# A change to a kernel

A Trainium2 kernel in raw Bass. Each change is traced through the code before it is run; then its result is given, and at the end why.

## The inputs

From the reference program:

~~~python
kernel_name = 'mk_metaformer_d1_conv_nhwc512_r4_fe1062'
_drawn_inputs = setup_inputs
def setup_inputs(seed: int=0):
    np.random.seed(seed)
    _w = jnp.asarray
    def _rec_inputs():
        import jax
        import jax.numpy as jnp
        _gk = jax.random.key(seed)
        x = -0.000125 + 0.9999 * jax.random.normal(jax.random.fold_in(_gk, 1), (16, 16, 16, 128), jnp.float32)
        return x
    x = _rec_inputs()
    def _L0_conv_setup():
        import jax, jax.numpy as jnp
        import numpy as np
        B, H, W, C = (16, 16, 16, 128)
        DIM, VDIM = (64, 64)
        key = jax.random.key(seed)
        ks = jax.random.split(key, 5)
        s = 0.02
        return {'x': jax.random.normal(ks[0], (B, H, W, C), jnp.float32), 'Wq': jax.random.normal(ks[1], (C, DIM), jnp.float32) * s, 'bq': jnp.zeros((DIM,), jnp.float32), 'Wk': jax.random.normal(ks[2], (C, VDIM), jnp.float32) * s, 'bk': jnp.zeros((VDIM,), jnp.float32), 'Wv': jax.random.normal(ks[3], (C, VDIM), jnp.float32) * s, 'bv': jnp.zeros((VDIM,), jnp.float32), 'Wr': jax.random.normal(ks[4], (DIM, C), jnp.float32) * s, 'br': jnp.zeros((C,), jnp.float32)}
    _L0_conv_all = _L0_conv_setup()
    _L0_conv_in = {k: v for k, v in _L0_conv_all.items() if k in ('Wq', 'bq', 'Wk', 'bk', 'Wv', 'bv', 'Wr', 'br')}
    del _L0_conv_all
    def _L0_ffn_setup():
        import jax, jax.numpy as jnp
        import numpy as np
        NUM_EXPERTS = 8
        TOP_K = 2
        key = jax.random.key(seed)
        ks = jax.random.split(key, 6)
        B, S, D, F, E = (2, 512, 128, 384, NUM_EXPERTS)
        scale = 0.02
        return {'x': jax.random.normal(ks[0], (B, S, D), dtype=jnp.float32), 'Wg': jax.random.normal(ks[1], (D, E), dtype=jnp.float32) * scale, 'W1': jax.random.normal(ks[2], (E, D, F), dtype=jnp.float32) * scale, 'W2': jax.random.normal(ks[3], (E, F, D), dtype=jnp.float32) * scale, 'W3': jax.random.normal(ks[4], (E, D, F), dtype=jnp.float32) * scale, 'b3': jax.random.normal(ks[5], (E, F), dtype=jnp.float32) * scale}
    _L0_ffn_all = _L0_ffn_setup()
    _L0_ffn_in = {k: v for k, v in _L0_ffn_all.items() if k in ('Wg', 'W1', 'W2', 'W3', 'b3')}
    del _L0_ffn_all
    return {'x': x, 'L0_conv_Wq': _L0_conv_in['Wq'], 'L0_conv_bq': _L0_conv_in['bq'], 'L0_conv_Wk': _L0_conv_in['Wk'], 'L0_conv_bk': _L0_conv_in['bk'], 'L0_conv_Wv': _L0_conv_in['Wv'], 'L0_conv_bv': _L0_conv_in['bv'], 'L0_conv_Wr': _L0_conv_in['Wr'], 'L0_conv_br': _L0_conv_in['br'], 'L0_ffn_Wg': _L0_ffn_in['Wg'], 'L0_ffn_W1': _L0_ffn_in['W1'], 'L0_ffn_W2': _L0_ffn_in['W2'], 'L0_ffn_W3': _L0_ffn_in['W3'], 'L0_ffn_b3': _L0_ffn_in['b3']}
def setup_inputs(seed=0):
    import zlib
    import numpy as np
    out = dict(_drawn_inputs(seed))
    spreads = {'L0_conv_bq': (0.0, 0.8),
     'L0_conv_bk': (0.0, 0.8),
     'L0_conv_bv': (0.0, 0.8),
     'L0_conv_br': (0.0, 0.1)}
    factors = {'L0_conv_Wq': 8.0,
     'L0_conv_Wk': 8.0,
     'L0_conv_Wv': 8.0,
     'L0_conv_Wr': 8.0,
     'L0_ffn_Wg': 8.0,
     'L0_ffn_W1': 7.884,
     'L0_ffn_W2': 7.832,
     'L0_ffn_W3': 7.863,
     'L0_ffn_b3': 8.0}
    for name, (base, spread) in spreads.items():
        noise = np.random.default_rng([zlib.crc32(name.encode()), seed]).standard_normal(out[name].shape)
        drawn = base * np.exp(spread * noise) if base else spread * noise
        out[name] = jnp.asarray(drawn.astype(out[name].dtype))
    for name, factor in factors.items():
        out[name] = (out[name] * factor).astype(out[name].dtype)
    return out
~~~

## The kernel

This version passes the check below. Parts that the changes do not touch are left out, as marked.

~~~python
from contextlib import ExitStack
import concourse.bass as bass
from concourse import mybir
F32 = mybir.dt.float32
F32R = mybir.dt.float32r
BF16 = mybir.dt.bfloat16
I32 = mybir.dt.int32
U32 = mybir.dt.uint32
ALU = mybir.AluOpType
ACT = mybir.ActivationFunctionType
AX = mybir.AxisListType
P = 128
LN_C_EPS = 1e-6
LN_T_EPS = 1e-5
def ds(start, size):
    return slice(start, start + size) if isinstance(start, int) else bass.ds(start, size)
class Step:
    def __init__(self, pair, offset):
        self.pair, self.offset = pair, offset
        self.par = offset % 2
        self.half = pair + offset // 2
        self.n = pair * 2 + offset
    def shift(self, k):
        return Step(self.pair, self.offset + k)
class Slot:
    def __init__(self, rnd, offset, ring, tiles):
        self.rnd, self.offset, self.size, self.tiles = rnd, offset, ring, tiles
        self.n = rnd * ring + offset
        self.par = offset % 2
        self.ring = offset % ring
        self.round = rnd + offset // ring
    def shift(self, k):
        return Slot(self.rnd, self.offset + k, self.size, self.tiles)
    def has(self, k):
        return not isinstance(self.n, int) or 0 <= self.n + k < self.tiles
def build(nc, x, Wq, bq, Wk, bk, Wv, bv, Wr, br, Wg, W1, W2, W3, b3, out):
    B, H, W, C = x.shape
    TOK = B * H * W
    NT = TOK // P
    DIM = Wq.shape[1]
    VDIM = Wk.shape[1]
    E, _, F = W1.shape
    TPU = 4
    NU = NT // TPU
    IMG = H * W
    K = 2
    KF = F // P
    REGION = TOK + P
    NS = (K * TOK + E * (P - 1)) // P
    SPARE = NS - K * TOK // P
    LOOPED = NU - 4
    ROW = P + 2
    RING = 8
    LAST_RING = 4
    DEST, WEIGHT = P, P + 1
# ... lines 56 to 61 left out
    with ExitStack() as ctx:
        def sb(name, shape, dt=F32):
            return ctx.enter_context(nc.sbuf_tensor(name, shape, dt))
        def sem(name):
            return ctx.enter_context(nc.semaphore(name))
        bank = [ctx.enter_context(nc.psum_tensor(f"bank{i}", [P, 512], F32)) for i in range(8)]
        ident = sb("ident", [P, P])
        earlier = sb("earlier", [P, P], BF16)
        all_ones = sb("all_ones", [P, P], BF16)
# ... lines 71 to 86 left out
        wqr = sb("wqr", [P, C])
        bq_wide = sb("bq_wide", [DIM, P])
        bqr = sb("bqr", [P, C])
        wg = sb("wg", [P, E])
# ... lines 91 to 97 stand in the diff
        mean_var = sb("mean_var", [P, 2, TPU, 2])
        var_eps = sb("var_eps", [P, 2, TPU])
        power = sb("power", [P, 2, TPU])
        rstd = sb("rstd", [P, 2, TPU])
        shift = sb("shift", [P, 2, TPU])
# ... lines 103 to 120 left out
        member = sb("member", [P, TPU, E], BF16)
# ... lines 122 to 127 left out
        place = sb("place", [P, TPU, E])
# ... lines 129 to 145 left out
        before_last = sb("before_last", [1, RING], I32)
        ring_tiles = sb("ring_tiles", [1, RING], I32)
        first_half = sb("first_half", [1, RING], I32)
        xs = [sb(f"xs{i}", [P, ROW]) for i in range(RING)]
# ... lines 150 to 156 stand in the diff
        w_flat = w_all[:].rearrange("p e j f -> p (e j f)")
# ... lines 158 to 165 stand in the diff
        small_in = sem("small_in")
        b3_in = sem("b3_in")
# ... lines 168 to 173 stand in the diff
        wqr_sb = sem("wqr_sb")
        x_in = [sem(f"x_in{i}") for i in range(2)]
        rstd_ready = sem("rstd_ready")
        shift_ready = sem("shift_ready")
# ... lines 178 to 185 left out
        pk_ps = sem("pk_ps")
        pk_sb = sem("pk_sb")
# ... lines 188 to 216 left out
        waited_pool = sem("waited_pool")
# ... lines 218 to 220 left out
        table_ready = sem("table_ready")
# ... lines 222 to 224 left out
        xs_in = [sem(f"xs_in{i}") for i in range(RING)]
        xst_ps = sem("xst_ps")
        xs_hi_ready = sem("xs_hi_ready")
        xs_lo_ready = sem("xs_lo_ready")
# ... lines 229 to 248 stand in the diff
        def at_least(eng, semaphore, value):
            if not (isinstance(value, int) and value <= 0):
                eng.wait_ge(semaphore, value)
        def wait_in_front(eng, own, *waits):
            for semaphore, value in waits:
                eng.wait_ge(semaphore, value)
            eng.sem_inc(own, 1)
        def exists(u):
            return not isinstance(u.n, int) or 0 <= u.n < NU
        def mean_var_read(n):
            return [] if isinstance(n, int) and n <= 0 else [(rstd_ready, n), (shift_ready, n)]
        def wait_norms(eng, m):
            if exists(m.shift(-1)):
                eng.wait_ge(xn_ready, m.n)
            else:
                at_least(eng, tn_ready, m.n - 3)
        def run_units(eng, iteration, first=2):
            for i in range(-2, first):
                iteration(Step(0, i))
            with eng.Fori(1, 1 + LOOPED // 2) as q:
                iteration(Step(q, first - 2))
# ... lines 270 to 276 stand in the diff
            for o in range(RING):
                step(Slot(0, o, RING, NS))
# ... lines 279 to 285 stand in the diff
            ahead = min(RING, NS - s.n) if isinstance(s.n, int) else RING
            _, values = nc.values_load_multi_w_load_instructions(
                slot_expert[0:1, ds(s.n - back, back + ahead)], engines=(engine,), min_val=0, max_val=E - 1,
                skip_runtime_bounds_check_because="VectorE clamps slot_expert to 0 .. E-1 when it writes it")
            for i, value in enumerate(values):
                experts[s.offset - back + i] = value
        @block.sync
        def _(sp):
            def load_x(u):
                at_least(sp, x_in[u.par], u.half * 16)
                sp.dma_start(x_all[:, ds(u.n * TPU, TPU), :].rearrange("p (b s) c -> p b (s c)", s=2),
                             x_tok[:, ds(u.n * 2, 2), :]).then_inc(x_in[u.par], 16)
            load_x(Step(0, 0))
            for dst, src in ((wkv[:, 0:VDIM], Wk), (wkv[:, VDIM:P], Wv),
                             (bkv[0:VDIM, :], bk.unsqueeze(1)), (bkv[VDIM:P, :], bv.unsqueeze(1))):
# ... lines 301 to 306 stand in the diff
                sp.dma_start(w_all[:, :, 2, k * C:(k + 1) * C],
                             W2[:, k * P:(k + 1) * P, :].rearrange("e p d -> p e d")).then_inc(expert_in, 16)
# ... lines 309 to 316 stand in the diff
                sp.dma_start(sorted_rows[first:first + P, :], pad_rows[:, E + i, :]).then_inc(pads_in, 16)
            def free_rows(u):
                sp.wait_ge(scattered[u.par], u.half * (16 * SCATTERS) + 16 * SCATTERS)
                sp.sem_inc(rows_free, 1)
            sp.sem_inc(rows_free, 2)
# ... lines 322 to 324 left out
            sp.wait_ge(count_ready, 1)
            for e in range(E):
                n_rows = sp.value_load(count_i[0:1, e:e + 1], min_val=0, max_val=TOK)
                sp.dma_start(sorted_rows[ds(n_rows + e * REGION, P), :], pad_rows[:, e, :]).then_inc(pads_in, 16)
            sp.wait_ge(table_ready, 1)
            def load_rows(q, b):
# ... lines 331 to 333 left out
                if isinstance(s, int) and s == 0:
                    sp.wait_ge(pads_in, 16 * (E + SPARE))
                    for i in range(2):
                        sp.wait_ge(scattered[i], 16 * SCATTERS * (NU // 2))
                sp.dma_start(xs[b][:], sorted_rows[ds(first, P), :]).then_inc(xs_in[b], 16)
# ... lines 339 to 365 left out
        def _(pe):
# ... lines 367 to 373 left out
            def transpose_xn(u):
                pe.wait_ge(xn_ready, u.n + 1)
                at_least(pe, xnt_sb, u.n)
                for t in range(TPU):
                    last = nc.tensor.transpose(bank[0][:, t * P:(t + 1) * P], xn[u.par][:, t, :], ident[:])
# ... lines 379 to 383 left out
            def transpose_probs(u):
                wait_in_front(pe, waited_pe, (probs_ready, u.n + 1), *([(pk_sb, u.n)] if exists(u.shift(-1)) else []))
                for t in range(TPU):
                    last = nc.tensor.transpose(bank[2][:, t * VDIM:(t + 1) * VDIM],
# ... lines 388 to 390 left out
            def weigh_tokens(u):
                pe.wait_ge(pk_sb, u.n + 1)
                at_least(pe, mix_sb, u.n)
                for m in range(2):
                    for s in range(2):
                        last = nc.tensor.matmul(bank[3][:, m * VDIM:(m + 1) * VDIM], xn[u.par][:, 2 * m + s, :],
                                                pk[:, 2 * m + s, :], start=(s == 0), stop=(s == 1))
                last.then_inc(xk_ps, 1)
            def mix_channels(u):
                pe.wait_ge(xk_sb, u.n + 1)
                at_least(pe, wqr_sb, 2)
                for m in range(2):
                    last = nc.tensor.matmul(bank[3][VDIM:P, P + m * C:P + (m + 1) * C],
                                            xk[:, m * VDIM:(m + 1) * VDIM], wqr[:], start=True, stop=True)
                last.then_inc(mix_ps, 1)
            def attend(u):
                pe.wait_ge(mix_sb, u.n + 1)
                at_least(pe, x1_ready, u.n)
                for t in range(TPU):
                    m, s = t // 2, t % 2
                    o = bank[4][:, t * C:(t + 1) * C]
                    last = nc.tensor.matmul(o, probs[u.par][VDIM:P, m, s * P:(s + 1) * P],
                                            mix[VDIM:P, m * C:(m + 1) * C], start=True, stop=True)
                last.then_inc(attn_ps, 1)
            def transpose_tn(u):
                pe.wait_ge(tn_ready, u.n + 1)
                at_least(pe, tnt_sb, u.n)
                for t in range(TPU):
                    last = nc.tensor.transpose(bank[5][:, t * P:(t + 1) * P], row_buf[u.par][:, t, 0, 0:C], ident[:])
                last.then_inc(tnt_ps, 1)
            def route(u):
                pe.wait_ge(tnt_sb, u.n + 1)
                at_least(pe, rows_ready, u.n)
                for t in range(TPU):
                    last = nc.tensor.matmul(bank[6][:, t * E:(t + 1) * E], tn_t[:, t * P:(t + 1) * P], wg[:],
                                            start=True, stop=True)
# ... lines 427 to 436 stand in the diff
                    last = nc.tensor.matmul(o[:, (t + 1) * E:TPU * E].rearrange("p (t e) -> p t e", e=E), all_ones[:],
# ... lines 438 to 475 stand in the diff
            pe.wait_ge(pool_consts, POOL_CONSTS)
            pe.wait_ge(kv_in, 16 * 4)
            run_units(pe, iteration)
            rank(Step(0, NU - 1))
            pe.wait_ge(rows_ready, NU)
# ... lines 481 to 487 stand in the diff
                nc.tensor.transpose(bank[0][:, 0:P], xs[s.ring][:, 0:P], ident[:]).then_inc(xst_ps, 1)
            def up(s, e):
                if not s.has(1):
                    pe.wait_ge(xs_lo_ready, s.n + 1)
                for j in range(2):
# ... lines 493 to 496 left out
                    nc.tensor.matmul(o, xs_hi[s.par][:], w[1], start=False, stop=True).then_inc((h_ps, g_ps)[j], 1)
            def transpose_act(s):
                pe.wait_ge(act_ready, s.n + 1)
                for k in range(KF):
                    last = nc.tensor.transpose(bank[5 + s.par][:, k * P:(k + 1) * P],
                                               act_rows[s.par][:, k * P:(k + 1) * P], ident[:])
                last.then_inc(actt_ps, 1)
            def down(s, e):
                pe.wait_ge(act_lo_ready, s.n + 1)
                at_least(pe, y_sb, s.n)
                for k in range(KF):
# ... lines 508 to 510 left out
                    last = nc.tensor.matmul(bank[7][:, 0:C], act_lo[s.par][:, k * P:(k + 1) * P], w[:, 0:C],
# ... lines 512 to 514 left out
            def step(s):
# ... lines 516 to 527 left out
        def _(act):
# ... lines 529 to 537 left out
            def normalise_x(u):
                act.wait_ge(shift_ready, u.n + 1)
                at_least(act, xk_ps, u.n - 1)
                for t in range(TPU):
                    last = nc.scalar.activation(xn[u.par][:, t, :],
# ... lines 543 to 549 left out
            def exp_kv(u):
                act.wait_ge(kv_bias, u.n + 1)
                at_least(act, probs_ready, u.n)
                for m in range(2):
                    last = nc.scalar.activation(exps[:, m, :], bank[1][:, m * IMG:(m + 1) * IMG], ACT.Exp,
                                                bias=exp_bias[:, m:m + 1], accum_out=exp_sum[:, m:m + 1])
                last.then_inc(exp_done, 1)
            def copy_pk(u):
                act.wait_ge(pk_ps, u.n + 1)
                at_least(act, xk_ps, u.n)
                nc.scalar.activation(pk[:], bank[2][:, 0:TPU * VDIM].rearrange("p (t v) -> p t v", t=TPU),
                                     ACT.Copy).then_inc(pk_sb, 1)
            def copy_xk(u):
                act.wait_ge(xk_ps, u.n + 1)
                at_least(act, mix_ps, u.n)
                nc.scalar.activation(xk[:], bank[3][:, 0:P], ACT.Copy).then_inc(xk_sb, 1)
# ... lines 566 to 569 left out
            def normalise_tiles(u, tiles):
                for t in tiles:
                    last = nc.scalar.activation(
                        row_buf[u.par][:, t, :, 0:C],
                        x1_all[:, ds(u.n * TPU + t, 1), :].broadcast_to([P, K, C]),
                        ACT.Identity, bias=shift[:, 1, t:t + 1], scale=rstd[:, 1, t:t + 1])
                if TPU - 1 in tiles:
                    last.then_inc(tn_ready, 1)
            def copy_tnt(u):
# ... lines 579 to 589 stand in the diff
            def exp_gap(u):
                act.wait_ge(gap_ready, u.n + 1)
                nc.scalar.activation(gap_exp[:], gap[:], ACT.Exp).then_inc(gap_exp_ready, 1)
            def iteration(i):
                new, old = i.shift(1), i.shift(-1)
# ... lines 595 to 598 left out
                if exists(i.shift(-2)):
                    exp_gap(i.shift(-2))
                if exists(old):
                    normalise_t(old)
                if exists(i):
# ... lines 604 to 609 stand in the diff
                    copy_products()
                if exists(new):
# ... lines 612 to 621 stand in the diff
            nc.scalar.activation(warm[:], gap_exp[0:1, 0:1], ACT.Silu)
            def copy_rows_t(s):
# ... lines 624 to 630 stand in the diff
                nc.scalar.activation(silu_h[s.par][:], bank[1 + s.par][:, 0:F], ACT.Silu).then_inc(silu_ready, 1)
            def copy_act_t(s):
# ... lines 633 to 644 stand in the diff
                if s.has(0):
                    silu(s)
# ... lines 647 to 653 stand in the diff
                act.dma_start(out_tok[:, ds(u.n * 2, 2), :],
                              both[:, ds((u.n * K + 1) * UC, UC)].rearrange("p (b m) -> p b m", b=2)
                              ).then_inc(out_done, 16)
# ... lines 657 to 661 left out
        def _(dve):
# ... lines 663 to 667 left out
            nc.vector.memset(all_ones[:], 1.0).then_inc(dve_consts, 1)
            dve.wait_ge(pool_consts, POOL_CONSTS)
# ... lines 670 to 673 left out
            def after(ins, semaphore, value):
                ins.then_inc(semaphore, 1)
                dve.wait_ge(semaphore, value)
            def stats_of_x(u):
                wait_in_front(dve, waited_dve, (x_in[u.par], u.half * 16 + 16))
                for t in range(TPU):
                    last = nc.vector.bn_stats(stats[:, 0, t, :],
# ... lines 681 to 683 left out
                for t in range(TPU):
                    last = nc.vector.bn_aggr(mean_var[:, 0, t, :], stats[:, 0, t, :])
                last.then_inc(bn_c_steps, 1)
            def stats_of_x1(u):
                wait_in_front(dve, waited_dve, (x1_ready, u.n + 1))
                for t in range(TPU):
                    last = nc.vector.bn_stats(stats[:, 1, t, :],
# ... lines 691 to 693 left out
                for t in range(TPU):
                    last = nc.vector.bn_aggr(mean_var[:, 1, t, :], stats[:, 1, t, :])
# ... lines 696 to 720 left out
            def normalise_probs(u):
# ... lines 722 to 724 left out
                for m in range(2):
                    last = nc.vector.tensor_scalar(probs[u.par][:, m, :], exps[:, m, :], inv_sum[:, m:m + 1], None, ALU.mult)
                last.then_inc(probs_ready, 1)
            def add_x(u):
                dve.wait_ge(attn_ps, u.n + 1)
                dve.wait_ge(x_br_ready, u.n + 1)
                nc.vector.tensor_tensor(x1_all[:, ds(u.n * TPU, TPU), :],
                                        bank[4][:].rearrange("p (t c) -> p t c", t=TPU),
                                        x1_all[:, ds(u.n * TPU, TPU), :], ALU.add).then_inc(x1_ready, 1)
            def choose(u):
                wait_in_front(dve, waited_dve, (logits_ps, u.n + 1))
                for t in range(TPU):
                    last = nc.vector.max(top[:, t, :], bank[6][:, t * E:(t + 1) * E])
                after(last, pick_steps, u.n * 3 + 1)
                nc.vector.tensor_tensor(gap[:], top[:, :, 1], top[:, :, 0], ALU.subtract).then_inc(gap_ready, 1)
                for t in range(TPU):
                    last = nc.vector.max_index(top_idx[:, t, :], top[:, t, :], bank[6][:, t * E:(t + 1) * E])
                after(last, pick_steps, u.n * 3 + 2)
                nc.vector.tensor_tensor(swapped[:], top_idx[:, :, 0], top_idx[:, :, 1], ALU.is_gt)
                after(nc.vector.tensor_tensor(
                    chosen[:], iota_e[:].unsqueeze(1).unsqueeze(1).broadcast_to([P, K, TPU, E]),
# ... lines 746 to 758 stand in the diff
                                        ALU.subtract).then_inc(w_lo_ready, 1)
            def weigh_and_place(u):
                rows_i = row_buf[u.par][:].bitcast(I32)
                dve.wait_ge(rows_free, u.n + 1)
                for k, way in ((0, TOK), (1, -TOK)):
                    nc.vector.scalar_tensor_tensor(
                        out=rows_i[:, :, k, DEST], in0=swapped[:], scalar=float(way),
                        in1=dest_ids[:, ds(u.n * TPU, TPU), k], op0=ALU.mult, op1=ALU.add)
                dve.wait_ge(gap_exp_ready, u.n + 1)
                after(nc.vector.tensor_scalar(gap_den[:], gap_exp[:], 1.0, None, ALU.add), weight_steps, u.n * 2 + 1)
                after(nc.vector.reciprocal(row_buf[u.par][:, :, 0, WEIGHT], gap_den[:]), weight_steps, u.n * 2 + 2)
# ... lines 770 to 776 stand in the diff
                                              place[:].unsqueeze(1).broadcast_to([P, K, TPU, E]), ALU.mult),
                      place_steps, u.n * 3 + 2)
                with nc.allow_low_precision("whole numbers below 2^24, and sums of up to four ones"):
                    nc.vector.tensor_reduce(position[u.par][:], place_of[:], AX.X, ALU.add)
                    after(nc.vector.tensor_reduce(member_sum[:], member[:].rearrange("p t e -> p e t"), AX.X, ALU.add),
                          place_steps, u.n * 3 + 3)
                nc.vector.tensor_tensor(seen[:], seen[:], member_sum[:], ALU.add).then_inc(rows_ready, 1)
            def iteration(i):
                new, old = i.shift(1), i.shift(-1)
# ... lines 786 to 796 stand in the diff
                    stats_of_x(i.shift(3))
                if exists(i):
                    add_x(i)
# ... lines 800 to 805 stand in the diff
                    weigh_and_place(old)
                if not isinstance(i.n, int) or i.n < NU:
                    find_shift(i.shift(3))
            stats_of_x(Step(0, 0))
            find_shift(Step(0, 0))
            dve.wait_ge(small_in, 16 * 5)
            nc.vector.tensor_copy(bq_wide[:], bq_col[:].broadcast_to([DIM, P])).then_inc(bq_wide_ready, 1)
# ... lines 813 to 837 left out
            link(nc.vector.tensor_scalar(slot_base[:], slot_e[:], float(REGION), None, ALU.mult))
            nc.vector.scalar_tensor_tensor(out=slot_row[:], in0=slot_in[:], scalar=float(P), in1=slot_base[:],
                                           op0=ALU.mult, op1=ALU.add).then_inc(table_ready, 1)
            link(nc.vector.tensor_tensor(before_last[:], ring_up[:], run[:, E - 2:E - 1].broadcast_to([1, RING]), ALU.add))
# ... lines 842 to 883 stand in the diff
                dve.wait_ge(y_in[u.ring][k], u.round * 16 + 16)
                if k == 1:
                    dve.wait_ge(half_ready, NU)
                nc.vector.tensor_tensor(y if k == 1 else x1, x1, y, ALU.add).then_inc(done, 1)
            for k, done in ((0, half_ready), (1, res_ready)):
                with dve.Fori(0, NU // LAST_RING) as q:
                    for o in range(LAST_RING):
                        add_half(Slot(q, o, LAST_RING, NU), k, done)
        @block.gpsimd
# ... lines 893 to 901 stand in the diff
            nc.gpsimd.iota(iota_ei[:], [[1, E]], base=0, channel_multiplier=0).then_inc(pool_consts, 1)
            nc.gpsimd.iota(region_i[:], [[REGION, E]], base=0, channel_multiplier=0).then_inc(pool_consts, 1)
            nc.gpsimd.iota(dest_ids[:].rearrange("p (b s) k -> p b s k", s=2), [[2 * P, NT // 2], [1, 2], [TOK, K]],
                           base=0, channel_multiplier=2).then_inc(pool_consts, 1)
            nc.gpsimd.iota(iota_si[:], [[1, NS]], base=0, channel_multiplier=0).then_inc(pool_consts, 1)
            nc.gpsimd.iota(ring_upi[:], [[-1, RING]], base=RING - 1, channel_multiplier=0).then_inc(pool_consts, 1)
            nc.gpsimd.iota(pad_rows[:].bitcast(I32)[:, :, DEST], [[P, E + SPARE]], base=K * TOK,
                           channel_multiplier=1).then_inc(pool_consts, 1)
            def scatter_rows(u):
                wait_in_front(pool, waited_pool, (tn_ready, u.n + 1), (rows_ready, u.n + 1))
                for k in range(K):
                    for t in range(TPU):
                        c = k * TPU + t
                        nc.gpsimd.indirect_dma_start(
                            out=sorted_rows.ap(),
                            out_offset=bass.IndirectOffsetOnAxis(ap=position[u.par][:, c:c + 1], axis=0),
                            in_=row_buf[u.par][:, t, k, :], in_offset=None).then_inc(scattered[u.par], 16)
            def find_rstd(m):
# ... lines 920 to 924 left out
                nc.gpsimd.tensor_tensor(var_eps[:], mean_var[:, :, :, 1], eps[:], ALU.add).then_inc(power_steps, 1)
                pool.wait_ge(power_steps, m.n + 1)
                nc.gpsimd.tensor_tensor(rstd[:], var_eps[:], power[:], ALU.pow).then_inc(rstd_ready, 1)
            def iteration(i):
                find_rstd(i.shift(2))
                if exists(i.shift(-2)):
                    scatter_rows(i.shift(-2))
            pool.wait_ge(dve_consts, 1)
# ... lines 933 to 943 stand in the diff
                    in_=ys[s.ring][:], in_offset=None).then_inc(y_out[s.ring], 16)
            for o in range(RING):
                scatter_results(Slot(0, o, RING, NS))
            with pool.Fori(1, NS // RING) as q:
# ... lines 948 to 967 left out
~~~

## The check

Each version is built for the chip and then run in the instruction-level simulator with its race detector on. The run must end, and the outputs must be finite and agree with the reference within bounds. A version can fail by a data race, a semaphore race, a deadlock, NaN or inf, wrong values, a read of memory that it has not written, or a refusal by the build. The simulator fills memory that was never written with NaN and refuses most reads of bytes that still belong to an earlier tile.

## Change 1, to the kernel above

~~~diff
--- before.py
+++ after.py
@@ -91,7 +91,9 @@
         w_all = sb("w_all", [P, E, 3, F])
         w_up = sb("w_up", [P, E, 2, 2, F], F32R)
         w_down = sb("w_down", [P, E, KF, 2, C], F32R)
-        b3_all = sb("b3_all", [P, E, F])
+        b3_row = sb("b3_row", [1, E, F])
+        center = sb("center", [P, P])
+        ones_row = sb("ones_row", [1, P])
         x_all = sb("x_all", [P, NT, C])
         x1_all = x_all
         stats = sb("stats", [P, 2, TPU, 6])
@@ -150,7 +152,6 @@
         xs_hi = [sb(f"xs_hi{i}", [P, P], F32R) for i in range(2)]
         xs_lo = [sb(f"xs_lo{i}", [P, P], F32R) for i in range(2)]
         silu_h = [sb(f"silu_h{i}", [P, F]) for i in range(2)]
-        gate = [sb(f"gate{i}", [P, F]) for i in range(2)]
         act_rows = [sb(f"act_rows{i}", [P, F]) for i in range(2)]
         act_hi = [sb(f"act_hi{i}", [P, F], F32R) for i in range(2)]
         act_lo = [sb(f"act_lo{i}", [P, F], F32R) for i in range(2)]
@@ -158,8 +159,8 @@
         UC = TPU * C
         both = w_flat[:, 0:NU * K * UC]
         ys = [w_flat[:, NU * K * UC + i * P:NU * K * UC + (i + 1) * P] for i in range(RING)]
+        y_low = [sb(f"y_low{i}", [P, C]) for i in range(2)]
         assert NU * K * UC + RING * P <= E * 3 * F
-        y_parts = [sb(f"y_parts{i}", [P, 2, C]) for i in range(2)]
         pool_consts = sem("pool_consts")
         dve_consts = sem("dve_consts")
         kv_in = sem("kv_in")
@@ -168,6 +169,9 @@
         expert_in = sem("expert_in")
         w_hi_ready = sem("w_hi_ready")
         w_lo_ready = sem("w_lo_ready")
+        centered_ps = sem("centered_ps")
+        up_hi_ready = sem("up_hi_ready")
+        up_lo_ready = sem("up_lo_ready")
         wq_t_ps = sem("wq_t_ps")
         wq_t_sb = sem("wq_t_sb")
         wqr_ps = sem("wqr_ps")
@@ -229,20 +233,20 @@
         h_ps = sem("h_ps")
         g_ps = sem("g_ps")
         silu_ready = sem("silu_ready")
-        gate_ready = sem("gate_ready")
         act_ready = sem("act_ready")
         actt_ps = sem("actt_ps")
         act_hi_ready = sem("act_hi_ready")
         act_lo_ready = sem("act_lo_ready")
         y_ps = sem("y_ps")
+        y_low_ready = sem("y_low_ready")
         y_sb = sem("y_sb")
-        y_sum = sem("y_sum")
         y_out = [sem(f"y_out{i}") for i in range(RING)]
         y_in = [[sem(f"y_in{i}_{k}") for k in range(K)] for i in range(LAST_RING)]
         half_ready = sem("half_ready")
         res_ready = sem("res_ready")
         out_done = sem("out_done")
-        POOL_CONSTS = 8
+        POOL_CONSTS = 9
+        RANK = 2 * TPU * E
         EXPERT_LOADS = 16 * (2 + KF)
         SCATTERS = K * TPU
         block = ctx.enter_context(nc.Block())
@@ -270,7 +274,7 @@
                 iteration(Step(q, first - 1))
             for i in range(first + LOOPED, NU + 1):
                 iteration(Step(0, i))
-        def run_slots(eng, step, before=None):
+        def run_slots(eng, step, before=None, behind=2):
             if before is not None:
                 before(Slot(0, 0, RING, NS))
             rounds = (NS - 1) // RING
@@ -279,7 +283,7 @@
             with eng.Fori(1, rounds) as q:
                 for o in range(RING):
                     step(Slot(q, o, RING, NS))
-            for n in range(rounds * RING, NS + 2):
+            for n in range(rounds * RING, NS + behind):
                 step(Slot(0, n, RING, NS))
         def load_experts(s, experts, engine):
             back = 0 if isinstance(s.n, int) and s.n == 0 else 4
@@ -301,6 +305,8 @@
                 sp.dma_start(dst, src).then_inc(kv_in, 16)
             for u in range(1, 4):
                 load_x(Step(0, u))
+            sp.dma_start(b3_row[:].rearrange("p e f -> p (e f)"),
+                         b3.rearrange("e f -> (e f)").unsqueeze(0)).then_inc(b3_in, 16)
             sp.dma_start(w_all[:, :, 0, :], W1.rearrange("e c f -> c e f")).then_inc(expert_in, 16)
             sp.dma_start(w_all[:, :, 1, :], W3.rearrange("e c f -> c e f")).then_inc(expert_in, 16)
             for k in range(KF):
@@ -309,8 +315,6 @@
             with sp.Fori(2, NU // 2) as q:
                 load_x(Step(q, 0))
                 load_x(Step(q, 1))
-            sp.dma_start(b3_all[:].rearrange("p e f -> p (e f)"),
-                         b3.rearrange("e f -> (e f)").partition_broadcast(P)).then_inc(b3_in, 16)
             sp.wait_ge(pool_consts, POOL_CONSTS)
             for i in range(SPARE):
                 first = E * REGION + i * P
@@ -427,10 +431,10 @@
                 last.then_inc(logits_ps, 1)
             def rank(u):
                 pe.wait_ge(member_ready, u.n + 1)
-                o = bank[7]
-                nc.tensor.matmul(o[:, 0:TPU * E], earlier[:], member[:].rearrange("p t e -> p (t e)"),
+                o = bank[6][:, RANK:RANK + TPU * E]
+                nc.tensor.matmul(o, earlier[:], member[:].rearrange("p t e -> p (t e)"),
                                  start=True, stop=False)
-                nc.tensor.matmul(o[:, 0:TPU * E].rearrange("p (t e) -> p t e", e=E), all_ones[:],
+                nc.tensor.matmul(o.rearrange("p (t e) -> p t e", e=E), all_ones[:],
                                  seen[:].unsqueeze(1).broadcast_to([P, TPU, E]), start=False, stop=False)
                 for t in range(TPU - 1):
                     rest = TPU - 1 - t
@@ -438,38 +442,51 @@
                                             member[:, t:t + 1, :].broadcast_to([P, rest, E]),
                                             start=False, stop=(rest == 1))
                 last.then_inc(rank_ps, 1)
-            def keep_busy(free_bank, n):
+            def keep_busy(n):
                 for _ in range(n):
-                    nc.tensor.matmul(bank[free_bank][:].rearrange("p (a b) -> p a b", a=4), all_ones[:],
+                    nc.tensor.matmul(bank[0][:].rearrange("p (a b) -> p a b", a=4), all_ones[:],
                                      all_ones[:].unsqueeze(1).broadcast_to([P, 4, P]), start=True, stop=True)
+            def center_up(u, j):
+                if j == 0:
+                    at_least(pe, expert_in, EXPERT_LOADS)
+                    at_least(pe, b3_in, 16)
+                at_least(pe, up_lo_ready, u.n * 2 + j)
+                o = bank[7][:, 0:F]
+                up_w = w_all[:, ds(u.n, 1), j, :].rearrange("p a f -> p (a f)")
+                last = nc.tensor.matmul(o, center[:], up_w, start=True, stop=(j == 0))
+                if j == 1:
+                    last = nc.tensor.matmul(o, ones_row[:], b3_row[:, ds(u.n, 1), :].rearrange("p a f -> p (a f)"),
+                                            start=False, stop=True)
+                last.then_inc(centered_ps, 1)
             def iteration(i):
                 new, old = i.shift(1), i.shift(-1)
-                keep_busy(7, 3)
+                keep_busy(3)
                 if exists(new):
                     transpose_xn(new)
-                keep_busy(7, 1)
+                if exists(old):
+                    center_up(old, 0)
                 if exists(i):
                     transpose_probs(i)
-                keep_busy(7, 1)
                 if exists(i.shift(-2)):
                     rank(i.shift(-2))
-                keep_busy(6, 1)
                 if exists(new):
                     project_kv(new)
                 if isinstance(i.n, int) and i.n == -1:
                     weights_product()
-                keep_busy(6, 2)
+                keep_busy(2)
                 if exists(i):
                     weigh_tokens(i)
-                    keep_busy(6, 2)
+                    keep_busy(2)
                     mix_channels(i)
-                keep_busy(6, 3)
+                keep_busy(2)
                 if exists(old):
                     transpose_tn(old)
-                keep_busy(6, 1)
+                keep_busy(1)
                 if exists(i):
                     attend(i)
-                keep_busy(6, 3)
+                if exists(old):
+                    center_up(old, 1)
+                keep_busy(2)
                 if exists(old):
                     route(old)
             pe.wait_ge(dve_consts, 2)
@@ -481,7 +498,7 @@
             nc.tensor.matmul(bank[7][:, 0:E], all_ones[:], seen[:], start=True, stop=True).then_inc(counts_ps, 1)
             pe.wait_ge(table_ready, 1)
             pe.wait_ge(w_lo_ready, E)
-            keep_busy(7, 24)
+            keep_busy(24)
             def transpose_rows(s):
                 at_least(pe, xs_lo_ready, s.n)
                 pe.wait_ge(xs_in[s.ring], 16 * s.round + 16)
@@ -579,11 +596,12 @@
                 act.wait_ge(tnt_ps, u.n + 1)
                 at_least(act, logits_ps, u.n)
                 nc.scalar.activation(tn_t[:], bank[5][:], ACT.Copy).then_inc(tnt_sb, 1)
-            def round_weights(u):
+            def round_up_weights(u, j):
+                act.wait_ge(centered_ps, u.n * 2 + j + 1)
+                nc.scalar.activation(w_up[:, ds(u.n, 1), j, 0, :].rearrange("p a f -> p (a f)"),
+                                     bank[7][:, 0:F], ACT.Copy).then_inc(up_hi_ready, 1)
+            def round_down_weights(u):
                 act.wait_ge(expert_in, EXPERT_LOADS)
-                nc.scalar.activation(w_up[:, ds(u.n, 1), :, 0, :].rearrange("p a j f -> p (a j) f"),
-                                     w_all[:, ds(u.n, 1), 0:2, :].rearrange("p a j f -> p (a j) f"),
-                                     ACT.Copy).then_inc(w_hi_ready, 1)
                 nc.scalar.activation(w_down[:, ds(u.n, 1), :, 0, :].rearrange("p a k c -> p (a k) c"),
                                      w_all[:, ds(u.n, 1), 2, :].rearrange("p a (k c) -> p (a k) c", k=KF),
                                      ACT.Copy).then_inc(w_hi_ready, 1)
@@ -604,6 +622,8 @@
                     copy_xk(i)
                 if exists(old):
                     normalise_tiles(old, [TPU - 1])
+                if exists(old):
+                    round_up_weights(old, 0)
                 first = isinstance(i.n, int) and i.n == -1
                 if first:
                     normalise_x(i.shift(2))
@@ -612,10 +632,11 @@
                     exp_kv(new)
                 if exists(old):
                     copy_tnt(old)
+                    round_up_weights(old, 1)
                 if exists(i.shift(2)) and not first:
                     normalise_x(i.shift(2))
                 if exists(i):
-                    round_weights(i)
+                    round_down_weights(i)
             run_units(act, iteration)
             exp_gap(Step(0, NU - 1))
             act.wait_ge(rows_ready, NU)
@@ -624,7 +645,7 @@
                 act.wait_ge(xst_ps, s.n + 1)
                 at_least(act, g_ps, s.n - 1)
                 at_least(act, xs_lo_ready, s.n - 1)
-                nc.scalar.activation(xs_hi[s.par][:], bank[0][:, 0:P], ACT.Copy).then_inc(xs_hi_ready, 1)
+                nc.scalar.activation(xs_hi[s.par][:], bank[0][:, 0:P], ACT.Copy, bias=1.0).then_inc(xs_hi_ready, 1)
             def silu(s):
                 act.wait_ge(h_ps, s.n + 1)
                 at_least(act, act_ready, s.n - 1)
@@ -633,12 +654,10 @@
                 act.wait_ge(actt_ps, s.n + 1)
                 at_least(act, y_ps, s.n - 1)
                 nc.scalar.activation(act_hi[s.par][:], bank[5 + s.par][:, 0:F], ACT.Copy).then_inc(act_hi_ready, 1)
-            def scale_result(s):
+            def copy_low_part(s):
                 act.wait_ge(y_ps, s.n + 1)
-                at_least(act, y_sum, s.n - 1)
-                nc.scalar.activation(y_parts[s.par][:].rearrange("p a c -> p (a c)"),
-                                     bank[7][:, 0:2 * C], ACT.Copy,
-                                     scale=xs[s.ring][:, WEIGHT:WEIGHT + 1]).then_inc(y_sb, 1)
+                at_least(act, y_sb, s.n - 1)
+                nc.scalar.activation(y_low[s.par][:], bank[7][:, C:2 * C], ACT.Copy).then_inc(y_low_ready, 1)
             def step(s):
                 if s.has(1):
                     copy_rows_t(s.shift(1))
@@ -647,7 +666,7 @@
                 if s.has(-1):
                     copy_act_t(s.shift(-1))
                 if s.has(-2):
-                    scale_result(s.shift(-2))
+                    copy_low_part(s.shift(-2))
             run_slots(act, step, copy_rows_t)
             def store(u):
                 act.wait_ge(res_ready, u.n + 1)
@@ -746,13 +765,14 @@
                     top_idx[:, :, 0:K].rearrange("p t k -> p k t").unsqueeze(3).broadcast_to([P, K, TPU, E]),
                     ALU.is_equal), pick_steps, u.n * 3 + 3)
                 nc.vector.tensor_tensor(member[:], chosen[:, 0], chosen[:, 1], ALU.add).then_inc(member_ready, 1)
-            def split_up_weights(u):
-                dve.wait_ge(w_hi_ready, u.n * 2 + 2)
-                nc.vector.tensor_tensor(w_up[:, ds(u.n, 1), :, 1, :].rearrange("p a j f -> p (a j) f"),
-                                        w_all[:, ds(u.n, 1), 0:2, :].rearrange("p a j f -> p (a j) f"),
-                                        w_up[:].bitcast(F32)[:, ds(u.n, 1), :, 0, :].rearrange("p a j f -> p (a j) f"),
-                                        ALU.subtract)
+            def split_up_weights(u, j):
+                dve.wait_ge(up_hi_ready, u.n * 2 + j + 1)
+                nc.vector.tensor_tensor(w_up[:, ds(u.n, 1), j, 1, :].rearrange("p a f -> p (a f)"),
+                                        bank[7][:, 0:F],
+                                        w_up[:].bitcast(F32)[:, ds(u.n, 1), j, 0, :].rearrange("p a f -> p (a f)"),
+                                        ALU.subtract).then_inc(up_lo_ready, 1)
             def split_down_weights(u):
+                dve.wait_ge(w_hi_ready, u.n + 1)
                 nc.vector.tensor_tensor(w_down[:, ds(u.n, 1), :, 1, :].rearrange("p a k c -> p (a k) c"),
                                         w_all[:, ds(u.n, 1), 2, :].rearrange("p a (k c) -> p (a k) c", k=KF),
                                         w_down[:].bitcast(F32)[:, ds(u.n, 1), :, 0, :].rearrange("p a k c -> p (a k) c"),
@@ -770,7 +790,8 @@
                 nc.vector.tensor_tensor(row_buf[u.par][:, :, 1, WEIGHT], gap_exp[:], row_buf[u.par][:, :, 0, WEIGHT],
                                         ALU.mult)
                 dve.wait_ge(rank_ps, u.n + 1)
-                after(nc.vector.tensor_tensor(place[:], bank[7][:, 0:TPU * E].rearrange("p (t e) -> p t e", e=E),
+                after(nc.vector.tensor_tensor(place[:],
+                                              bank[6][:, RANK:RANK + TPU * E].rearrange("p (t e) -> p t e", e=E),
                                               region[:].unsqueeze(1).broadcast_to([P, TPU, E]), ALU.add),
                       place_steps, u.n * 3 + 1)
                 after(nc.vector.tensor_tensor(place_of[:].rearrange("p (k t) e -> p k t e", k=K), chosen[:],
@@ -786,11 +807,11 @@
                 if exists(new):
                     max_kv(new)
                 if exists(old):
-                    split_up_weights(old)
+                    split_down_weights(old)
                 if exists(i):
                     add_mix_bias(i)
                 if exists(old):
-                    split_down_weights(old)
+                    split_up_weights(old, 0)
                 if exists(new):
                     normalise_probs(new)
                 if exists(i.shift(3)):
@@ -800,6 +821,7 @@
                     stats_of_x1(i)
                 if exists(old):
                     choose(old)
+                    split_up_weights(old, 1)
                 if exists(i.shift(2)):
                     add_br(i.shift(2))
                 if exists(old):
@@ -842,42 +864,38 @@
             link(nc.vector.tensor_single_scalar(ring_tiles[:], before_last[:], RING.bit_length() - 1,
                                                 ALU.arith_shift_right))
             nc.vector.tensor_scalar(first_half[:], ring_tiles[:], 1.0, 16.0, ALU.max, ALU.mult).then_inc(half_table, 1)
-            dve.wait_ge(table_ready, 1)
-            dve.wait_ge(b3_in, 16)
-            def add_b3(s, e):
+            def gated(s):
                 dve.wait_ge(g_ps, s.n + 1)
-                nc.vector.tensor_tensor(gate[s.par][:], bank[3 + s.par][:, 0:F],
-                                        b3_all[:, ds(e, 1), :].rearrange("p a f -> p (a f)"),
-                                        ALU.add).then_inc(gate_ready, 1)
-            def gated(s):
-                dve.wait_ge(gate_ready, s.n + 1)
                 dve.wait_ge(silu_ready, s.n + 1)
                 at_least(dve, actt_ps, s.n - 1)
-                nc.vector.tensor_tensor(act_rows[s.par][:], silu_h[s.par][:], gate[s.par][:],
-                                        ALU.mult).then_inc(act_ready, 1)
+                nc.vector.scalar_tensor_tensor(out=act_rows[s.par][:], in0=bank[3 + s.par][:, 0:F],
+                                               scalar=xs[s.ring][:, WEIGHT:WEIGHT + 1], in1=silu_h[s.par][:],
+                                               op0=ALU.mult, op1=ALU.mult).then_inc(act_ready, 1)
             def split_rows(s):
                 dve.wait_ge(xs_hi_ready, s.n + 1)
                 at_least(dve, g_ps, s.n - 1)
-                nc.vector.tensor_tensor(xs_lo[s.par][:], bank[0][:, 0:P], xs_hi[s.par][:].bitcast(F32),
-                                        ALU.subtract).then_inc(xs_lo_ready, 1)
+                nc.vector.scalar_tensor_tensor(out=xs_lo[s.par][:], in0=bank[0][:, 0:P], scalar=1.0,
+                                               in1=xs_hi[s.par][:].bitcast(F32), op0=ALU.add,
+                                               op1=ALU.subtract).then_inc(xs_lo_ready, 1)
             def split_act(s):
                 dve.wait_ge(act_hi_ready, s.n + 1)
                 at_least(dve, y_ps, s.n - 1)
                 nc.vector.tensor_tensor(act_lo[s.par][:], bank[5 + s.par][:, 0:F], act_hi[s.par][:].bitcast(F32),
                                         ALU.subtract).then_inc(act_lo_ready, 1)
-            dve_experts = {}
+            def sum_result(s):
+                dve.wait_ge(y_low_ready, s.n + 1)
+                at_least(dve, y_out[s.ring], s.round * 16)
+                nc.vector.tensor_tensor(ys[s.ring][:], bank[7][:, 0:C], y_low[s.par][:], ALU.add).then_inc(y_sb, 1)
             def step(s):
-                if s.has(0):
-                    if s.ring == 0:
-                        load_experts(s, dve_experts, mybir.EngineType.DVE)
+                if s.has(-3):
+                    sum_result(s.shift(-3))
                 if s.has(1):
                     split_rows(s.shift(1))
                 if s.has(0):
-                    add_b3(s, dve_experts[s.offset])
                     gated(s)
                 if s.has(-1):
                     split_act(s.shift(-1))
-            run_slots(dve, step, split_rows)
+            run_slots(dve, step, split_rows, behind=3)
             def add_half(u, k, done):
                 x1 = x1_all[:, ds(u.n * TPU, TPU), :].rearrange("p t c -> p (t c)")
                 y = both[:, ds((u.n * K + k) * UC, UC)]
@@ -893,9 +911,13 @@
         def _(pool):
             nc.gpsimd.memset(ident[:], 0.0)
             nc.gpsimd.memset(earlier[:], 1.0)
+            nc.gpsimd.memset(center[:], -1.0 / P)
+            nc.gpsimd.memset(ones_row[:], 1.0 / P)
             nc.gpsimd.memset(pad_rows[:], 0.0).then_inc(pool_steps, 1)
             pool.wait_ge(pool_steps, 1)
             nc.gpsimd.affine_select(out=ident[:], in_=ident[:], compare_op=ALU.not_equal, fill=1.0, base=0,
+                                    pattern=[[-1, P]], channel_multiplier=1).then_inc(pool_consts, 1)
+            nc.gpsimd.affine_select(out=center[:], in_=center[:], compare_op=ALU.not_equal, fill=1.0 - 1.0 / P, base=0,
                                     pattern=[[-1, P]], channel_multiplier=1).then_inc(pool_consts, 1)
             nc.gpsimd.affine_select(out=earlier[:], in_=earlier[:], compare_op=ALU.is_gt, fill=0.0, base=0,
                                     pattern=[[1, P]], channel_multiplier=-1).then_inc(pool_consts, 1)
@@ -933,11 +955,7 @@
             run_units(pool, iteration)
             scatter_rows(Step(0, NU - 1))
             def scatter_results(s):
-                pool.wait_ge(y_sb, s.n + 1)
-                at_least(pool, y_out[s.ring], s.round * 16)
-                nc.gpsimd.tensor_tensor(ys[s.ring][:], y_parts[s.par][:, 0, :], y_parts[s.par][:, 1, :],
-                                        ALU.add).then_inc(y_sum, 1)
-                wait_in_front(pool, waited_pool, (y_sum, s.n + 1))
+                wait_in_front(pool, waited_pool, (y_sb, s.n + 1))
                 nc.gpsimd.indirect_dma_start(
                     out=result_rows.ap(),
                     out_offset=bass.IndirectOffsetOnAxis(ap=xs[s.ring][:].bitcast(I32)[:, DEST:DEST + 1], axis=0),
~~~

### Trace

1. The hunks in order.
- `b3_all`, `gate`, `y_parts` go. `b3_row` [1,E,F], `center` [P,P], `ones_row` [1,P] and `y_low` x2 come.
- Semaphores `centered_ps`, `up_hi_ready`, `up_lo_ready`, `y_low_ready` come; `gate_ready` and `y_sum` go. `POOL_CONSTS` becomes 9, and `RANK` is 64.
- `run_slots` gains `behind`. The b3 DMA moves ahead of W1.
- PE: `rank` moves from bank 7 to bank 6 columns 64:96; `keep_busy` always uses bank 0; `center_up` writes bank 7.
- ACT: up weights are rounded from bank 7; `copy_rows_t` adds 1.0; `copy_low_part` replaces `scale_result`.
- DVE: up weights are split from bank 7; b3 add dropped; `gated` multiplies by the weight; `xs_lo` adds 1.0; `sum_result` is new, with `behind=3`.
- Pool: two memsets, one `affine_select`; the add leaves `scatter_results`.

2. Space, per partition: freed 12288 + 3072 + 2048 = 17408 bytes; added 12288 + 512 + 512 + 1024 = 14336. It shrinks. `ys` ends at 8192 + 1024 = 9216 = 8*3*384, so the assertion holds.

3. Algebra. `center` is I - 1/128, symmetric, so its product is W minus each column's mean, Wc, with column sums zero. Does adding 1.0 to x change the result? (x+1)·Wc = x·W - mean(W)·sum(x) + 0, and sum(x) is 0 because `normalise_tiles` stores a layer-normalised row. For j=1, `ones_row` (1/128) times b3 adds b3/128 to each row, and (x+1) sums to 128, so b3 returns once. Pad rows have weight 0. The router reads `tn_t`, which is not shifted. The weight multiplies act before the linear `down`, which equals scaling afterwards. Rounding against 1.0 is at the 1e-7 level, and hi/lo keep it. Values agree.

4. Constants. Printed increments of `pool_consts`: ident, earlier, iota_ei, region, dest_ids, iota_si, ring_upi, pad_rows = 8, plus center = 9. Is `center` filled before its select? Its memset precedes the `pad_rows` memset that raises `pool_steps`, which Pool waits on. `ones_row` is earlier on that queue than the counted selects; the Trainium skill calls GpSimd FIFO per core, and `pool_steps` already completes after it. `b3_row` is waited for by `at_least(pe, b3_in, 16)`, w_all by `EXPERT_LOADS` = 80.

5. Bank 7, phase one. With the default `first=2`, units run for i = -2..1, 2..5 in the loop, 6..8, so `old` is 0..7, matching E = 8. i=1: `center_up(0,0)` gives `centered_ps` 1; ACT copies, `up_hi_ready` 1; DVE waits 1, subtracts, `up_lo_ready` 1; `center_up(0,1)` waits 1. At i=5, u=4: waits 8 and 9. At i=8: waits 14 and 15. Can ACT and DVE read the bank together? No: the DVE read waits for the ACT copy and the next PE write waits for DVE. The j=1 pair is start then stop, with no other bank 7 matmul between.

6. Bank 6 now holds logits 0:32 and rank 64:96. Does `rank(i-2)` collide with `choose`? It waits `member_ready` i-1, after both logits reads of that unit; logits i-1 are routed later in the same PE iteration. Does `route` collide with the read of `place`? `route(u)` waits `rows_ready` u, raised after `place` of u-1. The start flag clears the bank's bits per the Trainium skill's PSUM page, but logits groups are single start/stop matmuls and no route falls inside rank's accumulation. Closed.

7. Bank 0 and `keep_busy`. Can it overwrite a transpose that has not been copied? After `transpose_xn(new)` no `keep_busy` comes until `project_kv(new)`, which consumes the copied `xnt`; its wait is in left-out lines, but it cannot read the copy safely without one. The next iteration's three come after that. `weights_product` has unseen banks: could its products sit in bank 0? ACT runs `normalise_x` of unit 1 before `copy_products`, and PE's `transpose_xn(1)` then overwrites bank 0, so the unchanged code would already have collided there. The final `keep_busy(24)` follows all the reads.

8. Cycles in phase one. PE iteration i+1 runs `center_up(i,0)` before `rank(i-1)`, and DVE iteration i waits for that rank in `weigh_and_place`. Does PE need anything behind the DVE wait? It needs `up_lo_ready` 2i, from `split_up_weights(i-1,1)`, placed before `weigh_and_place`. That split needs ACT's round, which needs `center_up(i-1,1)` after `attend(i)`. `attend` needs `add_mix_bias(i)`, before `split_up_weights(old,0)` on DVE; ACT's j=0 round lies before `exp_kv(new)`, while DVE's `normalise_probs(new)` lies after its j=0 split. `choose(old)` needs `route`, whose `copy_tnt` precedes the j=1 round. No cycle.

9. Handoff. `w_lo_ready` reaches 8 from one increment per unit; `w_hi_ready` u+1 matches ACT's single increment. Who protects `w_up` low of expert 7? PE waits `rows_ready` 8, which DVE raises after the last split, on a strict FIFO queue. The same wait covers the write of counts into bank 7.

10. Phase two. NS = 9208//128 = 71, rounds 8: steps 0..7, 8..63, 64..73. DVE sums n-3: first at 3, at 8 slot 5, at 73 slot 70. All 71 are covered. `y_low` slot n waits `y_sb` n-1, so sum n-2 has finished. `down(n)` waits `y_sb` n, so both ACT and DVE have left bank 7. `ys[ring]` waits `y_out` 16*round; scatter n cannot start before `y_sb` n+1, so no other increment can meet that wait. In the loop's first trip the value is 0, met at once.

11. Removed `gate_ready`: what guards bank 3+par for `up(s)`? PE's `transpose_act(s-2)` waited `act_ready` s-1, raised after `gated(s-2)` read it, if transposes precede as the one-step lag of the other engines suggests; PE's step order is left out. `xs` weight reads by DVE precede `y_sb` and thus the scatter; the reload wait is left out, but it must already cover the scatter's own DEST read. Delayed sums: sum(s-3) begins DVE step s, needs ACT step s-1 and PE's down(s-3); no later step is needed.

12. Operands: `gated` has one PSUM tensor, one SBUF tensor and a pointer scalar; `split_rows` likewise one PSUM input. ACT's immediate bias fits func(scale*in+bias). N = 384 fits a bank. Each new Pool operand is SBUF. `ys` aliases expert 7 of `w_all`: DVE's last splits waited for ACT and PE, so ACT's and PE's reads of it are finished.

13. Weighing: no fault is found. The riskiest new access is the shared bank 6, closed by `pe.wait_ge(member_ready, u.n + 1)` and `at_least(pe, rows_ready, u.n)`. Residual doubt rests on left-out PE step lines. The version is expected to pass.

Verdict before the run: it passes the check (chance of passing: 84 in 100).

### Result

The version passed the check. It also gave the right result on a Trainium2 chip.

## Why change 1 passed

A near version failed with a data race:

~~~text
PsumBankConflict: PSUM bank conflict (core 0): Activation READ(bank2) and the earlier PE WRITE(bank2) both use PSUM bank 2, partitions 0-31, and nothing orders them: the earlier instruction is PE instruction #55 and engine Activation is only synchronized with PE instructions through #51.
Prior Instruction I-867 :  PE Matmult out=[dt.float32@bank2_set+256:[[512, 128], [1, 256]]] in=[dt.bfloat16@all_ones_set:[[128, 128], [0, 2], [1, 128]], dt.bfloat16@all_ones_set:[[128, 128], [1, 128]]] start_tensor_calc=True stop_tensor_calc=True tile_size=(128, 128) tile_position=(0, 0) 
[cut]
~~~

From that version to this one (the hunks that bear on the fault; 5 others are left out):

~~~diff
--- before.py
+++ after.py
@@ -445,6 +445,6 @@
             def keep_busy(n):
                 for _ in range(n):
-                    nc.tensor.matmul(bank[2][:, 2 * P:4 * P].rearrange("p (a b) -> p a b", a=2), all_ones[:],
-                                     all_ones[:].unsqueeze(1).broadcast_to([P, 2, P]), start=True, stop=True)
+                    nc.tensor.matmul(bank[0][:].rearrange("p (a b) -> p a b", a=4), all_ones[:],
+                                     all_ones[:].unsqueeze(1).broadcast_to([P, 4, P]), start=True, stop=True)
             def center_up(u, j):
                 if j == 0:
@@ -464,16 +464,14 @@
                 if exists(new):
                     transpose_xn(new)
-                keep_busy(2)
+                if exists(old):
+                    center_up(old, 0)
                 if exists(i):
                     transpose_probs(i)
                 if exists(i.shift(-2)):
                     rank(i.shift(-2))
-                keep_busy(1)
                 if exists(new):
                     project_kv(new)
                 if isinstance(i.n, int) and i.n == -1:
                     weights_product()
-                if exists(old):
-                    center_up(old, 0)
                 keep_busy(2)
                 if exists(i):
~~~

The easiest place to break was the filler matmul in `keep_busy`, which nothing reads and no semaphore follows. It now writes `bank[0][:]`. In the printed PE order no filler stands between `transpose_xn(new)` and `project_kv(new)`. The transpose's result must be copied out of bank 0 before `project_kv` can use it, so later fillers find the bank read. The wait inside `project_kv` is not printed. `at_least(pe, xnt_sb, u.n)` keeps the next transpose behind the copy.

The near version sent the filler to `bank[2][:, 2 * P:4 * P]`. `copy_pk` reads bank 2 columns 0:256 after `act.wait_ge(pk_ps, u.n + 1)`, which orders it behind PE's instructions through the last transpose only. Fillers issued after `transpose_probs(i)` and before `weigh_tokens(i)`, which waits for `pk_sb`, were therefore unordered with that read. The message fits: the write is `bank2_set+256` with operands `all_ones_set`, PE instruction #55, and Activation is synchronized only through #51. It does not name the Activation instruction; `copy_pk` is the likely one.

The deciding rule, from the message and the PSUM page, is that two engines conflict by bank and 32-partition quadrant, even at disjoint columns. The page reports wrong reads and an error on trn2 when such accesses overlap. No chip run of the near version is shown.

The trace in hindsight. The forecast was right. Step 7 decided it, by finding no filler between `transpose_xn(new)` and `project_kv(new)`.

Step 10 is false in "In the loop's first trip the value is 0". With `Slot(1, o, RING, NS)` shifted by -3, the round is 0 only for o = 0 to 2. For o = 3 to 7 it is 1, and the wait is for 16. The wait still sits behind the right scatter.

Steps 7 and 11 rested on left-out lines: the `project_kv` wait, the banks of `weights_product`, the PE `step` order and the reload wait of `xs`. The passing run settles these for the simulator, and the chip run gave the right result.

To carry over. When a matmul whose output nobody reads is moved to another PSUM bank, check every other engine's read of that whole bank, not only of its columns, against the filler calls between the producing write and the wait that proves the read finished.
